# A change to a kernel

A Trainium2 kernel in Tile. Each change is traced through the code before it is run; then its result is given, and at the end why.

## The inputs

From the reference program:

~~~python
kernel_name = 'mk_gnn_ffn_d1_gnn_r8_7d8d88'
~~~

The reference program's inputs, by name, type and shape:

~~~text
x: float32 [1250, 512]
src: int32 [40000]
dst: int32 [40000]
L0_gnn_W1: float32 [512, 16]
L0_gnn_b1: float32 [16]
L0_gnn_W2: float32 [16, 512]
L0_gnn_b2: float32 [512]
L0_ffn_Wr: float32 [512, 8]
L0_ffn_br: float32 [8]
L0_ffn_W1: float32 [8, 512, 256]
L0_ffn_b1: float32 [8, 256]
L0_ffn_W2: float32 [8, 256, 512]
L0_ffn_b2: float32 [8, 512]
~~~

## The kernel

This version passes the check below.

~~~python
from contextlib import ExitStack
import concourse.bass as bass
import concourse.tile as tile
from concourse import mybir
from concourse.masks import make_identity
from concourse._compat import with_exitstack
F32 = mybir.dt.float32
F32R = mybir.dt.float32r
BF16 = mybir.dt.bfloat16
F16 = mybir.dt.float16
I32 = mybir.dt.int32
AF = mybir.ActivationFunctionType
ALU = mybir.AluOpType
AX = mybir.AxisListType
PSUM = bass.MemoryType.PSUM
DRAM = bass.MemoryType.DRAM
P = 125
NT = 10
N = P * NT
NCH = 320
BLOCKS = [(0, 128, 8), (128, 128, 12), (256, 64, 4)]
SPANS = [(0, 64, 6, 8), (64, 128, 8, 6), (128, 256, 12, 4), (256, 320, 4, 8)]
G = 16
ROFF = [0, 8, 20]
NREL = 24
PADL = 6
BW = 636
D = 512
KD = D // 128
F = 16
NE = 8
H = 256
EPS = 1e-5
LNC = [(0, 500), (500, 1000), (1000, 1250)]
C_R, C_W, C_M = F, F + NE, F + NE + F + 1
NA = C_M + 1
NS = 17
NS0 = 14
KZ = 66
NX = NA - C_R
NW = D + NX
@with_exitstack
def gnn_ffn_kernel(
    ctx: ExitStack,
    tc: tile.TileContext,
    x: bass.AP,
    xT: bass.AP,
    src: bass.AP,
    dst: bass.AP,
    g_w1: bass.AP,
    g_b1: bass.AP,
    g_w2: bass.AP,
    g_b2: bass.AP,
    f_wr: bass.AP,
    f_br: bass.AP,
    f_w1: bass.AP,
    f_b1: bass.AP,
    f_w2: bass.AP,
    f_b2: bass.AP,
    out: bass.AP,
):
    nc = tc.nc
    V = nc.vector
    A = nc.scalar
    MM = nc.tensor.matmul
    ctx.enter_context(tc.manual_schedule())
    ctx.enter_context(nc.allow_low_precision(reason="whole numbers, exact in their types"))
    const = ctx.enter_context(tc.tile_pool(name="const", bufs=1))
    dram = ctx.enter_context(tc.tile_pool(name="dram", bufs=1, space=DRAM))
    res = ctx.enter_context(tc.tile_pool(name="res", bufs=1))
    ps = ctx.enter_context(tc.tile_pool(name="ps", bufs=1, space=PSUM))
    build = ExitStack()
    wtile = const.tile([128, 512], BF16, name="wtile")
    V.memset(wtile, 0.0)
    act0 = const.tile([128, 1], F32, name="act0")
    V.memset(act0, 1.0)
    A.activation(act0, act0, AF.Sqrt)
    def keep_warm(dest, n):
        for _ in range(n):
            MM(dest, wtile[:, :128], wtile[:, :dest.shape[1]], start=True, stop=True)
    pwarm = ps.tile([128, 512], F32, name="pwarm", tag="A", bufs=3)
    keep_warm(pwarm, 11)
    idx = {}
    for name, a in (("src", src), ("dst", dst)):
        idx[name] = const.tile([128, 3, P], I32, name=f"idx_{name}")
        nc.sync.dma_start(idx[name][:, 0:2, :],
                          a[64 * P:].rearrange("(b q p) -> q b p", b=2, p=P))
        nc.sync.dma_start(idx[name][:, 2, :], a[:128 * P].rearrange("(q p) -> q p", p=P))
    wa = const.tile([128, KD, NA], F32, name="wa")
    w17 = res.tile([F + 1, D], F32, name="w17", tag="junk")
    nc.sync.dma_start(w17[:F], g_w2)
    nc.sync.dma_start(w17[F:], g_b2[None, :])
    nc.sync.dma_start(wa[:, :, :F], g_w1.rearrange("(k p) f -> p k f", p=128))
    nc.sync.dma_start(wa[:, :, C_R:C_W], f_wr.rearrange("(k p) e -> p k e", p=128))
    xs = res.tile([P, NT, D], F32, name="xs")
    xTs = res.tile([128, KD, N], F32, name="xTs", tag="xw")
    for name, T in (("T", 0), ("x", 0), ("T", 1), ("x", 1), ("x", 2), ("T", 2), ("x", 3), ("x", 4)):
        if name == "x":
            nc.sync.dma_start(xs[:, 2 * T:2 * T + 2, :],
                              x[250 * T:250 * T + 250].rearrange("(p j) d -> p j d", j=2))
        else:
            n0, n1 = LNC[T]
            nc.sync.dma_start(xTs[:, :, n0:n1], xT[:, :, n0:n1])
    w1 = res.tile([128, NE, KD, H], F32, name="w1")
    for e in range(NE):
        nc.sync.dma_start(w1[:, e], f_w1[e].rearrange("(k p) h -> p k h", p=128))
    ident = const.tile([128, 128], F32, name="ident")
    make_identity(nc, ident)
    identb = const.tile([128, 128], BF16, name="identb")
    A.copy(identb, ident)
    iota16 = const.tile([128, 128, G], BF16, name="iota16")
    nc.gpsimd.iota(iota16, pattern=[[1, 128], [0, G]], base=0, channel_multiplier=0,
                   allow_small_or_imprecise_dtypes=True)
    ones512 = const.tile([128, 128], F32, name="ones512")
    nc.gpsimd.memset(ones512, 1.0 / D)
    nc.gpsimd.memset(wa[:, :, C_M:], 1.0 / D)
    lim = const.tile([128, 3], F32, name="lim")
    nc.gpsimd.memset(lim[:, 1:2], 11.0)
    nc.gpsimd.memset(lim[:64, 0:1], 5.0)
    nc.gpsimd.memset(lim[64:, 0:1], 7.0)
    nc.gpsimd.memset(lim[:64, 2:3], 3.0)
    nc.gpsimd.memset(lim[64:, 2:3], 8192.0)
    one = const.tile([128, 1], F32, name="one")
    nc.gpsimd.memset(one, 1.0)
    eps = const.tile([128, 1], F32, name="eps")
    nc.gpsimd.memset(eps, EPS)
    onesb = const.tile([128, 128], BF16, name="onesb")
    nc.gpsimd.memset(onesb, 1.0)
    iota_x = const.tile([128, BW], F16, name="iota_x")
    nc.gpsimd.iota(iota_x, pattern=[[1, BW]], base=-PADL, channel_multiplier=0,
                   allow_small_or_imprecise_dtypes=True)
    iota_row = const.tile([128, 128], F32, name="iota_row")
    nc.gpsimd.iota(iota_row, pattern=[[1, 128]], base=0, channel_multiplier=0,
                   allow_small_or_imprecise_dtypes=True)
    iota_p = const.tile([128, 1], F32, name="iota_p")
    nc.gpsimd.iota(iota_p, pattern=[[0, 1]], base=0, channel_multiplier=1,
                   allow_small_or_imprecise_dtypes=True)
    iota_pi = const.tile([128, 1], I32, name="iota_pi")
    nc.gpsimd.iota(iota_pi, pattern=[[0, 1]], base=0, channel_multiplier=1)
    ta = const.tile([P, 2, NT], F32, name="ta")
    nc.gpsimd.iota(ta[:, 0].rearrange("p (T j) -> p T j", j=2), pattern=[[0, 5], [1, 2]],
                   base=1, channel_multiplier=2, allow_small_or_imprecise_dtypes=True)
    nc.gpsimd.iota(ta[:, 1].rearrange("p (T j) -> p T j", j=2), pattern=[[1, 5], [0, 2]],
                   base=0, channel_multiplier=0, allow_small_or_imprecise_dtypes=True)
    iota128 = const.tile([P, NS, NT], F32, name="iota128")
    nc.gpsimd.iota(iota128, pattern=[[128, NS], [0, NT]], base=0, channel_multiplier=0,
                   allow_small_or_imprecise_dtypes=True)
    gb1 = const.tile([P, F], F32, name="gb1")
    br = const.tile([P, NE], F32, name="br")
    wraw = const.tile([KZ, NW], F32, name="wraw")
    fbr = const.tile([3 * NE, H + D], F32, name="fbr")
    def late_loads():
        nc.sync.dma_start(gb1, g_b1[None, :].to_broadcast([P, F]))
        nc.sync.dma_start(br, f_br[None, :].to_broadcast([P, NE]))
        for i in range(4):
            nc.sync.dma_start(wraw[16 * i:16 * i + 16, :D], g_w2)
        nc.sync.dma_start(wraw[64:66, :D], g_b2[None, :].to_broadcast([2, D]))
        for i in range(3):
            nc.sync.dma_start(fbr[NE * i:NE * i + NE, :H], f_b1)
            nc.sync.dma_start(fbr[NE * i:NE * i + NE, H:], f_b2)
    def split_index(pool, i, name):
        half = pool.tile([128, 3, P], I32, name=f"half_{name}", tag=f"t0{name}")
        V.tensor_scalar(half, i, 1, None, op0=ALU.arith_shift_right)
        q = pool.tile([128, 3, P], I32, name=f"q_{name}", tag=f"t1{name}")
        V.tensor_scalar(q, half, 8389.0, None, op0=ALU.mult)
        par = pool.tile([128, 3, P], I32, name=f"par_{name}")
        V.tensor_scalar(par, i, 1, None, op0=ALU.bitwise_and)
        V.tensor_scalar(q, q, 20, None, op0=ALU.arith_shift_right)
        return half, q, par
    def index_lo(pool, half, q, name):
        lo = pool.tile([128, 3, P], BF16, name=f"lo_{name}")
        V.scalar_tensor_tensor(lo, q, -float(P), half, op0=ALU.mult, op1=ALU.add)
        return lo
    def index_hi(pool, q, par, name):
        hi = pool.tile([128, 3, P], BF16, name=f"hi_{name}")
        V.scalar_tensor_tensor(hi, q, 2.0, par, op0=ALU.mult, op1=ALU.add)
        return hi
    def by_edge(pool, v, name, dt):
        p_ = ps.tile([P, NCH], v.dtype, name=f"pe_{name}", tag="m", bufs=3)
        for b in range(3):
            m0, n, _ = BLOCKS[b]
            nc.tensor.transpose(p_[:, m0:m0 + n], v[:n, b, :],
                                (identb if v.dtype == BF16 else ident)[:n, :n])
        v_ = pool.tile([P, NCH], dt, name=f"e_{name}")
        A.copy(v_, p_)
        return v_
    def bc(v, n=F):
        return v[:, :, None].to_broadcast([P, NT, n])
    phc = res.tile([P, NT, NA], F32, name="phc")
    ss = res.tile([P, NT], F32, name="ss")
    a2 = res.tile([P, NT, F + 1], F32, name="a2")
    V.memset(a2[:, :, F:], 1.0)
    x1 = res.tile([P, 2, NT], F32, name="x1")
    r1 = res.tile([P, 2, NT], F32, name="r1")
    sc = res.tile([P, NT], F32, name="sc")
    dinv = r1[:, 0]
    dinv2 = res.tile([P, NT], F32, name="dinv2")
    b1d = res.tile([P, NT, F], F32, name="b1d")
    Cp = build.enter_context(tc.tile_pool(name="Cp", bufs=1))
    C = [Cp.tile([128, 10 * W, n], BF16, name=f"C{b}") for b, (m0, n, W) in enumerate(BLOCKS)]
    B = [Cp.tile([n, BW], BF16, name=f"B{b}") for b, (m0, n, W) in enumerate(BLOCKS)]
    cnt = [Cp.tile([n, W // 2, 2], BF16, name=f"cnt{b}") for b, (m0, n, W) in enumerate(BLOCKS)]
    wk = build.enter_context(tc.tile_pool(name="wk", bufs=1))
    flag = wk.tile([1, 1], I32, name="flag")
    edges = ExitStack()
    ed = edges.enter_context(tc.tile_pool(name="ed", bufs=1))
    half, q, par = split_index(ed, idx["src"], "f")
    lo = index_lo(ed, half, q, "f")
    e_lo = by_edge(ed, lo, "lo", BF16)
    pw = ps.tile([128, KD, F + 1], F32, name="pw", tag="m", bufs=3)
    for k in range(KD):
        nc.tensor.transpose(pw[:, k, :], w17[:, k * 128:(k + 1) * 128], ident[:F + 1, :F + 1])
    A.copy(wa[:, :, C_W:C_M], pw)
    pc = ps.tile([128, C_M], F32, name="pc", tag="m", bufs=3)
    for k in range(KD):
        MM(pc, ones512, wa[:, k, :C_M], start=(k == 0), stop=(k == KD - 1))
    keep_warm(pwarm, 4)
    dmin = ed.tile([128, 3], I32, name="dmin")
    V.tensor_reduce(dmin, idx["dst"], axis=AX.X, op=ALU.min)
    dm2 = ed.tile([128, 3], I32, name="dm2")
    V.tensor_scalar(dm2, dmin, 1, None, op0=ALU.arith_shift_right)
    nd20 = ed.tile([128, 3], F32, name="nd20")
    V.tensor_scalar(nd20, dm2, -20.0, None, op0=ALU.mult)
    hi = index_hi(ed, q, par, "f")
    rel10 = ed.tile([128, 3, P], BF16, name="rel10")
    for b in range(3):
        A.activation(rel10[:, b], idx["dst"][:, b], AF.Identity, scale=10.0, bias=nd20[:, b:b + 1])
    cb = ed.tile([128, 3, P], BF16, name="cb")
    V.tensor_add(cb, rel10, hi)
    e_cb = by_edge(ed, cb, "cb", BF16)
    V.tensor_sub(wa[:, :, :C_M], wa[:, :, :C_M], pc[:, None, :].to_broadcast([128, KD, C_M]))
    olo = [ed.tile([P, 128, G], BF16, name=f"olo{i}") for i in range(2)]
    ocb = [ed.tile([P, 120, G], BF16, name=f"ocb{i}") for i in range(2)]
    for i in range(2):
        nc.gpsimd.memset(olo[i][:, P:, :], 0.0)
    nc.gpsimd.memset(C[0][:, 60:80, 0:64], 0.0)
    late_loads()
    groups = []
    for m0, m1, W, nb in SPANS:
        b = [i for i, (a, n, _) in enumerate(BLOCKS) if a <= m0 < a + n][0]
        groups += [(g, W, nb, b) for g in range(m0, m1, G)]
    def onehots(i):
        g, W, nb, b = groups[i]
        V.tensor_tensor(olo[i % 2][:, :P, :], e_lo[:, None, g:g + G].to_broadcast([P, P, G]),
                        iota16[:P, :P, :], op=ALU.is_equal)
        V.tensor_tensor(ocb[i % 2][:, :10 * W, :],
                        e_cb[:, None, g:g + G].to_broadcast([P, 10 * W, G]),
                        iota16[:P, :10 * W, :], op=ALU.is_equal)
    def counts(i, warm=0):
        g, W, nb, b = groups[i]
        for s in range(0, G, nb):
            n = min(nb, G - s)
            pb = ps.tile([128, n, 10 * W], F32, name=f"pb{g}_{s}", tag="A", bufs=3)
            if s == 0:
                keep_warm(pb.rearrange("p c n -> p (c n)"), warm)
            for c in range(n):
                MM(pb[:, c, :], olo[i % 2][:, :, s + c], ocb[i % 2][:, :10 * W, s + c],
                   start=True, stop=True)
            mo = g + s - BLOCKS[b][0]
            A.copy(C[b][:, :10 * W, mo:mo + n], pb.rearrange("p c n -> p n c"))
    xw = wk.tile([NA, N], F32, name="xw")
    phs = {}
    nx0 = ed.tile([P, NT], F32, name="nx0")
    for t in range(0, NT, 2):
        nc.gpsimd.tensor_scalar(nx0[:, t:t + 2], xs[:, t:t + 2, 0], -1.0, None, op0=ALU.mult)
    def ln_w1(i):
        c, k = divmod(i, KD)
        n0, n1 = LNC[c]
        if k == 0:
            phs[c] = ps.tile([NA, 512], F32, name=f"ph{c}", tag="ph")
        MM(phs[c][:, :n1 - n0], wa[:, k, :], xTs[:, k, n0:n1], start=(k == 0), stop=(k == KD - 1))
        if k == KD - 1:
            A.copy(xw[:, n0:n1], phs[c][:, :n1 - n0])
    def ln_turn():
        pt = ps.tile([P, NT, NA], F32, name="pt", tag="pa")
        for t in range(NT):
            nc.tensor.transpose(pt[:, t, :], xw[:, t * P:t * P + P], ident[:NA, :NA])
        A.copy(phc, pt)
    junk = res.tile([P, D], F32, name="junk", tag="junk")
    def ln_square(t):
        A.activation(junk, xs[:, t, :], AF.Square, bias=nx0[:, t:t + 1], accum_out=ss[:, t:t + 1])
    dm2f = ed.tile([128, 3], F32, name="dm2f")
    def count_rel(b, pcnt):
        m0, n, W = BLOCKS[b]
        ohr = ed.tile([P, W, n], BF16, name=f"ohr{b}", tag=("t0f", "ohr", "t1f")[b])
        V.tensor_tensor(
            ohr[:, :W, :n].rearrange("p w (g i) -> p w g i", i=G),
            e_rel[:, m0:m0 + n].rearrange("p (g i) -> p g i", i=G)[:, None].to_broadcast(
                [P, W, n // G, G]),
            iota16[:P, 0:10 * W:10, None, :].to_broadcast([P, W, n // G, G]), op=ALU.is_equal)
        for r in range(W):
            c = ROFF[b] + r
            MM(pcnt[:n, c:c + 1], ohr[:, r, :n], onesb[:P, :1], start=True, stop=True)
        A.copy(cnt[b].rearrange("p r j -> p (r j)"), pcnt[:n, ROFF[b]:ROFF[b] + W])
        V.tensor_scalar(B[b], iota_x[:n], dm2f[:n, b:b + 1], None, op0=ALU.is_equal)
    def window_ops(t):
        for b, (m0, n, W) in enumerate(BLOCKS):
            for r in range(W // 2):
                o = PADL + P * t - r
                yield b, r, B[b][:n, o:o + 128]
    def degree(pdeg, t):
        ops = list(window_ops(t))
        for i, (b, r, lhsT) in enumerate(ops):
            MM(pdeg[:, t, :], lhsT, cnt[b][:, r, :], start=(i == 0), stop=(i == len(ops) - 1))
    h3 = [wk.tile([P, NT, 3, F], BF16, name=f"h3_{i}") for i in range(2)]
    hf = wk.tile([P, NT, F], F32, name="hf")
    rest = wk.tile([P, NT, F], F32, name="rest")
    pa = {}
    y3s = {}
    JOBS = [(0, 0, 4), (0, 4, 8), (1, 0, 4), (1, 4, 8), (1, 8, 12), (2, 0, 4)]
    def first_parts():
        yield V.tensor_mul(h3[0][:, :, 0, :], phc[:, :, :F], bc(sc))
        yield V.tensor_mul(hf, phc[:, :, :F], bc(sc))
        yield V.tensor_sub(rest, hf, h3[0][:, :, 0, :])
        yield V.tensor_copy(h3[0][:, :, 1, :], rest)
        yield V.tensor_sub(h3[0][:, :, 2, :], rest, h3[0][:, :, 1, :])
    def window_sums(layer, q):
        b, r0, r1 = JOBS[q]
        n = BLOCKS[b][1]
        py = ps.tile([128, 10, 3, F], F32, name=f"py{layer}_{q}", tag="m", bufs=3)
        for r in range(r0, r1):
            for h in range(NT):
                MM(py[:n, r - r0].rearrange("p c f -> p (c f)"), C[b][:P, r * 10 + h, :],
                   h3[layer][:, h].rearrange("p c f -> p (c f)"), start=(h == 0),
                   stop=(h == NT - 1))
        return py
    def window_parts(layer, q, py):
        b, r0, r1 = JOBS[q]
        n, nr = BLOCKS[b][1], r1 - r0
        y = wk.tile([128, 4, F], F32, name=f"y{layer}_{q}", tag="y", bufs=2)
        y3 = wk.tile([128, 4, 3, F], BF16, name=f"y3{layer}_{q}", tag="y3", bufs=3)
        V.tensor_reduce(y[:n, :nr], py[:n, :nr].rearrange("p r c f -> p r f c"), axis=AX.X,
                        op=ALU.add)
        V.tensor_copy(y3[:n, :nr, 0, :], y[:n, :nr])
        V.tensor_sub(y[:n, :nr], y[:n, :nr], y3[:n, :nr, 0, :])
        V.tensor_copy(y3[:n, :nr, 1, :], y[:n, :nr])
        V.tensor_sub(y3[:n, :nr, 2, :], y[:n, :nr], y3[:n, :nr, 1, :])
        y3s[layer, q] = y3
    def combine(layer, q):
        b, r0, r1 = JOBS[q]
        n = BLOCKS[b][1]
        if q == 0:
            pa[layer] = ps.tile([128, 5, 2, 3, F], F32, name=f"pa{layer}", tag="pa")
        for r in range(r0, r1, 2):
            for t in range(5):
                o = PADL + P * t - r // 2
                MM(pa[layer][:, t].rearrange("p j c f -> p (j c f)"), B[b][:n, o:o + 128],
                   y3s[layer, q][:n, r - r0:r - r0 + 2].rearrange("p j c f -> p (j c f)"),
                   start=(q == 0 and r == r0 and t == 0), stop=False, skip_group_check=True)
    def loops(layer):
        MM(pa[layer].rearrange("p t j c f -> p (t j c f)"), identb[:P],
           h3[layer].rearrange("p t c f -> p (t c f)"), start=False, stop=True,
           skip_group_check=True)
        V.tensor_reduce(hf, pa[layer][:P].rearrange("p t j c f -> p (t j) f c"), axis=AX.X,
                        op=ALU.add)
    dm = ed.tile([P, NT], F32, name="dm")
    wid = ed.tile([128, 3], F32, name="wid")
    dmax = ed.tile([128, 3], F32, name="dmax")
    py = {}
    for i in range(len(groups)):
        onehots(i)
        if i == 0:
            for k in range(KD):
                ln_w1(k)
        counts(i)
        if i == 2:
            e_rel = by_edge(ed, rel10, "rel", BF16)
            V.tensor_copy(dm2f, dm2)
            V.tensor_reduce(dmax, idx["dst"], axis=AX.X, op=ALU.max)
            V.scalar_tensor_tensor(wid, dm2, -2.0, dmax, op0=ALU.mult, op1=ALU.add)
            V.tensor_tensor(wid, wid, lim, op=ALU.is_gt)
            pv = ps.tile([1, 3], F32, name="pv", tag="m", bufs=3)
            MM(pv, one, wid, start=True, stop=True)
        if i == 3:
            V.tensor_reduce(flag, pv, axis=AX.X, op=ALU.max)
        if 1 <= i <= 8:
            ln_w1(i + 3)
        if 1 <= i <= NT:
            ln_square(i - 1)
        if i in (3, 4, 5):
            if i == 3:
                pcnt = ps.tile([128, NREL], F32, name="pcnt", tag="m", bufs=3)
            count_rel(i - 3, pcnt)
        if i == 9:
            ln_turn()
        if 6 <= i <= 10:
            if i == 6:
                pdeg = ps.tile([128, 5, 2], F32, name="pdeg", tag="m", bufs=3)
            degree(pdeg, i - 6)
        if i == 11:
            V.tensor_scalar(x1[:, 0], pdeg[:P].rearrange("p t j -> p (t j)"), 1.0, None,
                            op0=ALU.add)
            V.tensor_add(dm, phc[:, :, C_M], nx0)
            V.tensor_mul(dm, dm, dm)
            V.scalar_tensor_tensor(ss, dm, -float(D), ss, op0=ALU.mult, op1=ALU.add)
            V.tensor_scalar(x1[:, 1], ss, 1.0 / D, EPS, op0=ALU.mult, op1=ALU.add)
            A.activation(r1, x1, AF.Sqrt)
        if i == 12:
            V.reciprocal(r1, r1)
            V.tensor_mul(sc, r1[:, 0], r1[:, 1])
            parts = first_parts()
            for _ in range(2):
                next(parts)
        if i == 13:
            for _ in parts:
                pass
        if 14 <= i <= 18:
            py[i - 14] = window_sums(0, i - 14)
        if 15 <= i <= 19:
            window_parts(0, i - 15, py[i - 15])
        if 16 <= i:
            combine(0, i - 16)
        if i == 16:
            V.tensor_mul(dinv2, dinv, dinv)
            V.tensor_mul(b1d, gb1[:, None, :].to_broadcast([P, NT, F]), bc(dinv))
    py[5] = window_sums(0, 5)
    combine(0, 4)
    window_parts(0, 5, py[5])
    combine(0, 5)
    loops(0)
    edges.close()
    w2 = res.tile([128, NE, 2, D], F32, name="w2", tag="xw")
    for e in range(NE):
        nc.sync.dma_start(w2[:, e], f_w2[e].rearrange("(m p) o -> p m o", p=128))
    V.tensor_mul(hf, hf, bc(dinv2))
    V.tensor_add(hf, hf, b1d)
    V.tensor_scalar(h3[1][:, :, 0, :], hf, 0.0, None, op0=ALU.max)
    V.scalar_tensor_tensor(rest, hf, 0.0, h3[1][:, :, 0, :], op0=ALU.max, op1=ALU.subtract)
    V.tensor_copy(h3[1][:, :, 1, :], rest)
    V.tensor_sub(h3[1][:, :, 2, :], rest, h3[1][:, :, 1, :])
    py = {0: window_sums(1, 0)}
    for q in range(6):
        if q < 5:
            py[q + 1] = window_sums(1, q + 1)
        window_parts(1, q, py[q])
        if q:
            combine(1, q - 1)
    combine(1, 5)
    loops(1)
    V.tensor_mul(a2[:, :, :F], hf, bc(dinv))
    def general_path():
        with ExitStack() as gs:
            ga = gs.enter_context(tc.tile_pool(name="ga", bufs=1))
            gw = gs.enter_context(tc.tile_pool(name="gw", bufs=2))
            eg = {}
            for name in ("src", "dst"):
                half, q, par = split_index(ga, idx[name], f"g{name}")
                lo = index_lo(ga, half, q, f"g{name}")
                hi = index_hi(ga, q, par, f"g{name}")
                eg[name] = (by_edge(ga, lo, f"glo{name}", F32),
                            by_edge(ga, hi, f"ghi{name}", F32))
            def onehots(name, m, dt):
                lo, hi = eg[name]
                o = gw.tile([P, P], dt, name=f"o{name}{m}", tag=f"o{name}{dt}")
                V.tensor_scalar(o, iota_row[:P, :P], lo[:, m:m + 1], None, op0=ALU.is_equal)
                oh = gw.tile([P, NT], dt, name=f"oh{name}{m}", tag=f"oh{name}{dt}")
                V.tensor_scalar(oh, iota_row[:P, :NT], hi[:, m:m + 1], None, op0=ALU.is_equal)
                return o, oh
            pdeg = ps.tile([P, NT], F32, name="gpdeg", tag="ph")
            for m in range(NCH):
                o, oh = onehots("dst", m, BF16)
                MM(pdeg, o, oh, start=(m == 0), stop=(m == NCH - 1))
            gd = ga.tile([P, NT], F32, name="gd")
            V.tensor_scalar(gd, pdeg, 1.0, None, op0=ALU.add)
            A.activation(gd, gd, AF.Sqrt)
            V.reciprocal(gd, gd)
            V.tensor_mul(sc, gd, r1[:, 1])
            hs = ga.tile([P, NT, F], F32, name="ghs")
            V.tensor_mul(hs, phc[:, :, :F], bc(sc))
            h3 = ga.tile([P, NT, 3, F], BF16, name="gh3")
            rest = ga.tile([P, NT, F], F32, name="grest")
            for layer in range(2):
                V.tensor_copy(h3[:, :, 0, :], hs)
                V.tensor_sub(rest, hs, h3[:, :, 0, :])
                V.tensor_copy(h3[:, :, 1, :], rest)
                V.tensor_sub(h3[:, :, 2, :], rest, h3[:, :, 1, :])
                acc = ps.tile([P, NT, F], F32, name=f"gacc{layer}", tag="pa")
                for m in range(NCH):
                    o, oh = onehots("src", m, BF16)
                    pT = ps.tile([P, P], BF16, name=f"pT{layer}_{m}", tag="m", bufs=3)
                    nc.tensor.transpose(pT, o, identb[:P, :P])
                    oT = gw.tile([P, P], BF16, name=f"oT{layer}_{m}", tag="oT")
                    A.copy(oT, pT)
                    pg = ps.tile([P, NT, 3 * F], F32, name=f"pg{layer}_{m}", tag="A", bufs=3)
                    MM(pg.rearrange("p t f -> p (t f)"), oT, h3.rearrange("p t c f -> p (t c f)"),
                       start=True, stop=True)
                    pick = gw.tile([P, NT, 3 * F], F32, name=f"pick{layer}_{m}", tag="pick")
                    V.tensor_mul(pick, pg, bc(oh, 3 * F))
                    msg = gw.tile([P, F], F32, name=f"msg{layer}_{m}", tag="msg")
                    V.tensor_reduce(msg, pick.rearrange("p t (c f) -> p f c t", c=3), axis=AX.XY,
                                    op=ALU.add)
                    od, odh = onehots("dst", m, F32)
                    put = gw.tile([P, NT, F], F32, name=f"put{layer}_{m}", tag="put")
                    V.tensor_mul(put, bc(odh), msg[:, None, :].to_broadcast([P, NT, F]))
                    MM(acc.rearrange("p t f -> p (t f)"), od, put.rearrange("p t f -> p (t f)"),
                       start=(m == 0), stop=(m == NCH - 1))
                V.tensor_add(hs, acc, hs)
                V.tensor_mul(hs, hs, bc(gd))
                if layer == 0:
                    V.tensor_add(hs, hs, gb1[:, None, :].to_broadcast([P, NT, F]))
                    V.scalar_tensor_tensor(hs, hs, 0.0, bc(gd), op0=ALU.max, op1=ALU.mult)
            V.tensor_copy(a2[:, :, :F], hs)
    general = nc.values_load(flag[0:1, 0:1], min_val=0, max_val=1)
    with tc.If(general > 0):
        general_path()
    build.close()
    rt = ctx.enter_context(tc.tile_pool(name="rt", bufs=1))
    fp = ctx.enter_context(tc.tile_pool(name="fp", bufs=2))
    dd = dram.tile([N, D], F32, name="dd")
    MASK = -4096
    def high(dest, v):
        V.tensor_scalar(dest.bitcast(I32), v.bitcast(I32), MASK, None, op0=ALU.bitwise_and)
    pwT = ps.tile([128, KD, KZ], F32, name="pwT", tag="m", bufs=3)
    for k in range(KD):
        nc.tensor.transpose(pwT[:, k, :], wraw[:, k * 128:(k + 1) * 128], ident[:KZ, :KZ])
    wT = rt.tile([128, KD, KZ], F32, name="wT")
    A.copy(wT, pwT)
    pwr = ps.tile([KZ, NX], F32, name="pwr", tag="m", bufs=3)
    for k in range(KD):
        MM(pwr, wT[:, k, :], wa[:, k, C_R:], start=(k == 0), stop=(k == KD - 1))
    A.copy(wraw[:, D:], pwr)
    isl = rt.tile([KZ, 3], F32, name="isl")
    isi = rt.tile([KZ, 2], I32, name="isi")
    V.tensor_scalar(isi[:, 0:1], iota_pi[:KZ], 4, None, op0=ALU.arith_shift_right)
    V.tensor_scalar(isi[:, 1:2], isi[:, 0:1], 1, None, op0=ALU.bitwise_and)
    V.tensor_scalar(isl[:, 0:1], iota_p[:KZ], 65.0, None, op0=ALU.is_equal)
    V.tensor_tensor(isl[:, 1:2], isl[:, 0:1], isi[:, 1:2], op=ALU.add)
    V.tensor_scalar(isl[:, 2:3], isl[:, 1:2], -1.0, 1.0, op0=ALU.mult, op1=ALU.add)
    wh = rt.tile([KZ, NW], F32, name="wh")
    high(wh, wraw)
    wl = rt.tile([KZ, NW], F32, name="wl")
    V.tensor_sub(wl, wraw, wh)
    V.tensor_scalar(wh, wh, isl[:, 2:3], None, op0=ALU.mult)
    wst = rt.tile([KZ, NW], F32R, name="wst")
    V.scalar_tensor_tensor(wst, wl, isl[:, 1:2], wh, op0=ALU.mult, op1=ALU.add)
    fbp = rt.tile([3 * NE, 3, H + D], BF16, name="fbp")
    fbx = rt.tile([3 * NE, H + D], F32, name="fbx")
    V.tensor_copy(fbp[:, 0], fbr)
    V.tensor_sub(fbx, fbr, fbp[:, 0])
    V.tensor_copy(fbp[:, 1], fbx)
    V.tensor_sub(fbp[:, 2], fbx, fbp[:, 1])
    isb = rt.tile([3 * NE, 4], F32, name="isb")
    V.tensor_scalar(isb[:, 0:1], iota_p[:3 * NE], float(NE), None, op0=ALU.is_ge)
    V.tensor_scalar(isb[:, 1:2], iota_p[:3 * NE], float(2 * NE), None, op0=ALU.is_ge)
    V.tensor_tensor(isb[:, 2:3], isb[:, 0:1], isb[:, 1:2], op=ALU.add)
    V.scalar_tensor_tensor(isb[:, 3:4], isb[:, 2:3], -float(NE), iota_p[:3 * NE], op0=ALU.mult,
                           op1=ALU.add)
    fb3 = rt.tile([3 * NE, H + D], BF16, name="fb3")
    fsel = rt.tile([3 * NE, 3], F32, name="fsel")
    V.tensor_scalar(fsel, iota_row[:3 * NE, :3], isb[:, 2:3], None, op0=ALU.is_equal)
    V.tensor_scalar(fb3, fbp[:, 0], fsel[:, 0:1], None, op0=ALU.mult)
    for i in (1, 2):
        V.scalar_tensor_tensor(fb3, fbp[:, i], fsel[:, i:i + 1], fb3, op0=ALU.mult, op1=ALU.add)
    reset = rt.tile([P, NE, NT], BF16, name="reset")
    V.memset(reset, 1.0)
    V.memset(reset[:, :, 0:1], 0.0)
    tri = rt.tile([P, 128], BF16, name="tri")
    V.tensor_scalar(tri, iota_row[:P], iota_p[:P], -1.0, op0=ALU.is_le, op1=ALU.mult)
    ones9 = rt.tile([128, NE + 1], F32, name="ones9")
    V.memset(ones9, 1.0)
    nti = rt.tile([128, NE + 1], I32, name="nti")
    V.memset(nti, 0)
    z = rt.tile([P, NT, KZ], F32, name="z")
    V.memset(z[:, :, 64:66], 1.0)
    a2b = a2[:, :, None, :F].to_broadcast([P, NT, 2, F])
    zh = z[:, :, 0:32].rearrange("p t (i f) -> p t i f", i=2)
    V.tensor_scalar(zh.bitcast(I32), a2b.bitcast(I32), MASK, None, op0=ALU.bitwise_and)
    V.tensor_sub(z[:, :, 32:64].rearrange("p t (i f) -> p t i f", i=2), a2b, zh)
    zT = rt.tile([KZ, NT, P], F32R, name="zT")
    pax = ps.tile([P, NT, NX], F32, name="pax", tag="pa")
    for t0 in range(0, NT, 4):
        n = min(4, NT - t0)
        pz = ps.tile([KZ, 4, P], F32, name=f"pzT{t0}", tag="m", bufs=3)
        for i in range(n):
            nc.tensor.transpose(pz[:, i, :], z[:, t0 + i, :], ident[:P, :P])
        A.copy(zT[:, t0:t0 + n, :], pz[:, :n, :])
    for t in range(NT):
        MM(pax[:, t, :], zT[:, t, :], wst[:, D:], start=True, stop=True)
    for t in range(NT):
        po = ps.tile([P, D], F32, name=f"pz{t}", tag="A", bufs=3)
        MM(po, zT[:, t, :], wst[:, :D], start=True, stop=True)
        if t % 2 == 0:
            dt_ = fp.tile([P, 2, D], F32, name=f"dt{t}", tag="dt", bufs=3)
        A.copy(dt_[:, t % 2], po)
        if t % 2:
            T = t // 2
            nc.sync.dma_start(dd[250 * T:250 * T + 250].rearrange("(p j) d -> p j d", j=2), dt_)
        if t == 4:
            qf = rt.tile([P, NT, F + 1], F32, name="qf")
            V.scalar_tensor_tensor(qf, phc[:, :, C_W:C_M], 2.0, pax[:, :, NE:NE + F + 1],
                                   op0=ALU.mult, op1=ALU.add)
            lg = rt.tile([P, NT, NE], F32, name="lg")
            V.tensor_add(lg, pax[:, :, :NE], phc[:, :, C_R:C_W])
            V.tensor_mul(qf, qf, a2)
            sd = rt.tile([P, NT], F32, name="sd")
            V.tensor_reduce(sd, qf, axis=AX.X, op=ALU.add)
            V.tensor_add(sd, sd, ss)
            A.activation(sd, sd, AF.Sqrt, scale=1.0 / D, bias=eps[:P])
    bs = rt.tile([P, NT, NE], F32, name="bs")
    V.tensor_mul(bs, br[:, None, :].to_broadcast([P, NT, NE]), bc(sd, NE))
    V.tensor_add(lg, lg, bs)
    best = rt.tile([P, NT], F32, name="best")
    V.tensor_reduce(best, lg, axis=AX.X, op=ALU.max)
    key = rt.tile([P, NT, NE], F32, name="key")
    V.tensor_tensor(key, lg, bc(best, NE), op=ALU.is_equal)
    V.scalar_tensor_tensor(key, key, -float(NE), iota_row[:P, None, :NE].to_broadcast([P, NT, NE]),
                           op0=ALU.mult, op1=ALU.add)
    V.tensor_reduce(best, key, axis=AX.X, op=ALU.min)
    mask = rt.tile([P, NE, NT], BF16, name="mask")
    V.tensor_tensor(mask.rearrange("p e t -> p t e"), key, bc(best, NE), op=ALU.is_equal)
    run = rt.tile([P, NE, NT], BF16, name="run")
    V.tensor_tensor_scan(run.rearrange("p e t -> p (e t)"), reset.rearrange("p e t -> p (e t)"),
                         mask.rearrange("p e t -> p (e t)"), 0.0, op0=ALU.mult, op1=ALU.add)
    pn = ps.tile([128, NE], F32, name="pn", tag="m", bufs=3)
    MM(pn, onesb[:P], run[:, :, NT - 1], start=True, stop=True)
    prk = ps.tile([128, NE, NT], F32, name="prk", tag="m", bufs=3)
    MM(prk.rearrange("p e t -> p (e t)"), onesb[:P], run.rearrange("p e t -> p (e t)"),
       start=True, stop=False)
    MM(prk.rearrange("p e t -> p (e t)"), tri, mask.rearrange("p e t -> p (e t)"),
       start=False, stop=True)
    ni = rt.tile([128, NE], I32, name="ni")
    V.tensor_scalar(ni, pn, 127.0, None, op0=ALU.add)
    V.tensor_scalar(nti[:, 1:], ni, 7, None, op0=ALU.arith_shift_right)
    base = rt.tile([128, NE + 1], F32, name="base")
    V.tensor_tensor_scan(base, ones9, nti, 0.0, op0=ALU.mult, op1=ALU.add)
    slot = rt.tile([P, NE, NT], F32, name="slot")
    V.scalar_tensor_tensor(slot, base[:P, :NE, None].to_broadcast([P, NE, NT]), 128.0, prk[:P],
                           op0=ALU.mult, op1=ALU.add)
    V.tensor_mul(slot, slot, mask)
    sl = rt.tile([P, NT], F32, name="sl")
    V.tensor_reduce(sl, slot.rearrange("p e t -> p t e"), axis=AX.X, op=ALU.add)
    sli = rt.tile([P, 2, NT], I32, name="sli")
    V.tensor_copy(sli[:, 0], sl)
    V.tensor_scalar(sli[:, 1], sli[:, 0], 127, None, op0=ALU.bitwise_and)
    slb = rt.tile([P, NT], BF16, name="slb")
    V.tensor_copy(slb, sli[:, 1])
    V.tensor_sub(sl, sl, sli[:, 1])
    ohr = rt.tile([P, 128, NT], BF16, name="ohr")
    V.tensor_tensor(ohr, slb[:, None, :].to_broadcast([P, 128, NT]), iota16[:P, :, :NT],
                    op=ALU.is_equal)
    oht = rt.tile([P, NS, NT], F32, name="oht")
    V.tensor_tensor(oht, sl[:, None, :].to_broadcast([P, NS, NT]), iota128, op=ALU.is_equal)
    tv = rt.tile([P, 2, NS, NT], BF16, name="tv")
    for i in range(2):
        V.tensor_mul(tv[:, i], oht, ta[:, i, None, :].to_broadcast([P, NS, NT]))
    ptk = ps.tile([128, 2, NS], F32, name="ptk", tag="m", bufs=3)
    for t in range(NT):
        MM(ptk.rearrange("p a s -> p (a s)"), ohr[:, :, t],
           tv[:, :, :, t].rearrange("p a s -> p (a s)"), start=(t == 0), stop=(t == NT - 1))
    ge = rt.tile([128, NS, NE], F32, name="ge")
    V.tensor_tensor(ge, iota_row[:, :NS, None].to_broadcast([128, NS, NE]),
                    base[:, None, 1:].to_broadcast([128, NS, NE]), op=ALU.is_ge)
    ej = rt.tile([128, NS], F32, name="ej")
    V.tensor_reduce(ej, ge, axis=AX.X, op=ALU.add)
    tk = rt.tile([128, 2, NS], F32, name="tk")
    V.tensor_copy(tk, ptk)
    tok = rt.tile([128, NS], F32, name="tok")
    V.scalar_tensor_tensor(tok, tk[:, 1], 250.0, tk[:, 0], op0=ALU.mult, op1=ALU.add)
    gix = rt.tile([128, NS], I32, name="gix")
    V.tensor_scalar(gix, tok, -1.0, 0.0, op0=ALU.add, op1=ALU.max)
    V.tensor_scalar(ej, ej, float(NE - 1), None, op0=ALU.min)
    eji = rt.tile([1, NS + 3], I32, name="eji")
    V.tensor_copy(eji[:, :NS], ej[0:1])
    V.tensor_copy(eji[:, NS:NS + 1], base[0:1, NE:])
    bsel = rt.tile([3 * NE, NS, 128], BF16, name="bsel")
    bs0 = rt.tile([3 * NE, NS], BF16, name="bs0")
    V.tensor_scalar(bs0, ej[:3 * NE], isb[:, 3:4], None, op0=ALU.is_equal)
    A.copy(bsel, bs0[:, :, None].to_broadcast([3 * NE, NS, 128]))
    emp = rt.tile([128, NS], F32, name="emp")
    V.tensor_scalar(emp, tok, 0.0, 8192.0, op0=ALU.is_equal, op1=ALU.mult)
    six = rt.tile([128, NS], I32, name="six")
    V.scalar_tensor_tensor(six, tok, -1.0, emp, op0=ALU.add, op1=ALU.add)
    scatters = []
    S = {}
    def gather(j):
        for name, a in (("xg", x), ("dg", dd)):
            S[name, j] = fp.tile([128, D], F32, name=f"{name}{j}", tag=name,
                                 bufs=5 if name == "xg" else 3)
            nc.gpsimd.indirect_dma_start(
                out=S[name, j], out_offset=None, in_=a,
                in_offset=bass.IndirectOffsetOnAxis(ap=gix[:, j:j + 1], axis=0))
    def norm_a(j):
        xg = S["xg", j]
        mu = fp.tile([128, 2], F32, name=f"mu{j}", tag="mu", bufs=3)
        V.scalar_tensor_tensor(xg, xg, 1.0, S["dg", j], op0=ALU.mult, op1=ALU.add,
                               accum_out=mu[:, 0:1])
        V.tensor_scalar(mu[:, 1:2], mu[:, 0:1], -1.0 / D, None, op0=ALU.mult)
        jk = fp.tile([128, D], F32, name=f"jk{j}", tag="jk")
        rs = fp.tile([128, 1], F32, name=f"rs{j}", tag="rs", bufs=3)
        A.activation(jk, xg, AF.Square, bias=mu[:, 1:2], accum_out=rs)
        A.activation(rs, rs, AF.Sqrt, scale=1.0 / D, bias=eps)
        S["mu", j], S["rs", j] = mu, rs
    def norm_b(j):
        rs = S["rs", j]
        V.reciprocal(rs, rs)
        xn = fp.tile([128, D], F32, name=f"xn{j}", tag="xn")
        V.tensor_scalar(xn, S["xg", j], S["mu", j][:, 1:2], rs, op0=ALU.add, op1=ALU.mult)
        S["xn", j] = xn
    def turn_x(j):
        pt = ps.tile([128, KD, 128], F32, name=f"pt{j}", tag="A", bufs=3)
        for k in range(KD):
            nc.tensor.transpose(pt[:, k, :], S["xn", j][:, k * 128:(k + 1) * 128], ident)
        S["xnT", j] = fp.tile([128, KD, 128], F32, name=f"xnT{j}", tag="xnT")
        A.copy(S["xnT", j], pt)
    def layer1(j):
        S["e", j] = e = nc.tensor.value_load(eji[0:1, j:j + 1], min_val=0, max_val=NE - 1)
        p1 = ps.tile([128, H], F32, name=f"p1{j}", tag="m", bufs=3)
        MM(p1, bsel[:, j, :], fb3[:, :H], start=True, stop=False)
        for k in range(KD):
            MM(p1, S["xnT", j][:, k, :], w1[:, bass.ds(e, 1), k, :], start=False,
               stop=(k == KD - 1))
        S["h", j] = fp.tile([128, H], F32, name=f"h{j}", tag="h")
        A.activation(S["h", j], p1, AF.Relu)
    def turn_h(j):
        p_ = ps.tile([128, 2, 128], F32, name=f"ph{j}", tag="m", bufs=3)
        for m in range(2):
            nc.tensor.transpose(p_[:, m, :], S["h", j][:, m * 128:(m + 1) * 128], ident)
        S["hT", j] = fp.tile([128, 2, 128], F32, name=f"hT{j}", tag="hT")
        A.copy(S["hT", j], p_)
    def layer2(j):
        p2 = ps.tile([128, D], F32, name=f"p2{j}", tag="A", bufs=3)
        MM(p2, bsel[:, j, :], fb3[:, H:], start=True, stop=False)
        for m in range(2):
            MM(p2, S["hT", j][:, m, :], w2[:, bass.ds(S["e", j], 1), m, :], start=False,
               stop=(m == 1))
        ot = fp.tile([128, D], F32, name=f"ot{j}", tag="ot", bufs=3)
        V.tensor_add(ot, S["xg", j], p2)
        s_ = nc.gpsimd.indirect_dma_start(
            out=out, out_offset=bass.IndirectOffsetOnAxis(ap=six[:, j:j + 1], axis=0),
            in_=ot, in_offset=None, bounds_check=N - 1, oob_is_err=False)
        for o in scatters:
            tc.declare_no_dep(s_.ins, o.ins, reason="rows of other tokens")
        scatters.append(s_)
    def ffn(j0, j1):
        def on(f, j):
            if j0 <= j < j1:
                f(j)
        for j in range(j0 - 4, j1):
            on(gather, j + 4)
            on(norm_a, j + 3)
            on(norm_b, j + 2)
            on(turn_x, j + 1)
            on(turn_h, j)
            on(layer1, j + 1)
            on(layer2, j)
    ffn(0, NS0)
    more = nc.values_load(eji[0:1, NS:NS + 1], min_val=0, max_val=NS)
    with tc.If(more > NS0):
        ffn(NS0, NS)
_INS = [
    "x", "xT", "src", "dst", "L0_gnn_W1", "L0_gnn_b1", "L0_gnn_W2", "L0_gnn_b2", "L0_ffn_Wr",
    "L0_ffn_br", "L0_ffn_W1", "L0_ffn_b1", "L0_ffn_W2", "L0_ffn_b2",
]
def kernel(**inputs):
    import numpy as np
    import concourse.bacc as bacc
    from concourse.bass_utils import run_bass_kernel_spmd
    nc = bacc.Bacc("TRN2", target_bir_lowering=False, num_devices=1)
    x = np.asarray(inputs["x"]).reshape(5, P, 2, KD, 128)
    inputs = dict(inputs, xT=x.transpose(4, 3, 0, 2, 1).reshape(128, KD, NT * P))
    arrays, args = {}, []
    for name in _INS:
        a = np.ascontiguousarray(inputs[name])
        arrays[f"in_{name}"] = a
        args.append(nc.dram_tensor(f"in_{name}", a.shape, mybir.dt.from_np(a.dtype),
                                   kind="ExternalInput").ap())
    out = nc.dram_tensor("out", (N, D), F32, kind="ExternalOutput").ap()
    with tile.TileContext(nc) as tc:
        gnn_ffn_kernel(tc, *args, out)
    r = run_bass_kernel_spmd(nc, [arrays], core_ids=[0])
    return r.results[0]["out"]
~~~

## The check

Each version is built for the chip and then run in the instruction-level simulator with its race detector on. The run must end, and the outputs must be finite and agree with the reference within bounds. A version can fail by a data race, a semaphore race, a deadlock, NaN or inf, wrong values, a read of memory that it has not written, or a refusal by the build. The simulator fills memory that was never written with NaN and refuses most reads of bytes that still belong to an earlier tile. Tile gives a tile its slot at its first write; tiles of one tag take their slots in the order in which the code first writes them, while other ready work may be reordered; a deadlock over slots is found when the kernel is built.

## Change 1, to the kernel above

~~~diff
--- before.py
+++ after.py
@@ -239,13 +239,26 @@
     for m0, m1, W, nb in SPANS:
         b = [i for i, (a, n, _) in enumerate(BLOCKS) if a <= m0 < a + n][0]
         groups += [(g, W, nb, b) for g in range(m0, m1, G)]
-    def onehots(i):
+    chains = []
+    def step(n):
+        for _ in range(n):
+            while chains:
+                c = chains.pop(0)
+                try:
+                    next(c)
+                except StopIteration:
+                    continue
+                chains.append(c)
+                break
+    def onehots(i, n):
         g, W, nb, b = groups[i]
         V.tensor_tensor(olo[i % 2][:, :P, :], e_lo[:, None, g:g + G].to_broadcast([P, P, G]),
                         iota16[:P, :P, :], op=ALU.is_equal)
+        step(n)
         V.tensor_tensor(ocb[i % 2][:, :10 * W, :],
                         e_cb[:, None, g:g + G].to_broadcast([P, 10 * W, G]),
                         iota16[:P, :10 * W, :], op=ALU.is_equal)
+        step(n)
     def counts(i, warm=0):
         g, W, nb, b = groups[i]
         for s in range(0, G, nb):
@@ -306,14 +319,24 @@
     hf = wk.tile([P, NT, F], F32, name="hf")
     rest = wk.tile([P, NT, F], F32, name="rest")
     pa = {}
-    y3s = {}
     JOBS = [(0, 0, 4), (0, 4, 8), (1, 0, 4), (1, 4, 8), (1, 8, 12), (2, 0, 4)]
-    def first_parts():
+    def first_parts(pdeg):
+        yield V.tensor_scalar(x1[:, 0], pdeg[:P].rearrange("p t j -> p (t j)"), 1.0, None,
+                              op0=ALU.add)
+        yield V.tensor_add(dm, phc[:, :, C_M], nx0)
+        yield V.tensor_mul(dm, dm, dm)
+        yield V.scalar_tensor_tensor(ss, dm, -float(D), ss, op0=ALU.mult, op1=ALU.add)
+        V.tensor_scalar(x1[:, 1], ss, 1.0 / D, EPS, op0=ALU.mult, op1=ALU.add)
+        yield A.activation(r1, x1, AF.Sqrt)
+        yield V.reciprocal(r1, r1)
+        yield V.tensor_mul(sc, r1[:, 0], r1[:, 1])
         yield V.tensor_mul(h3[0][:, :, 0, :], phc[:, :, :F], bc(sc))
         yield V.tensor_mul(hf, phc[:, :, :F], bc(sc))
         yield V.tensor_sub(rest, hf, h3[0][:, :, 0, :])
         yield V.tensor_copy(h3[0][:, :, 1, :], rest)
         yield V.tensor_sub(h3[0][:, :, 2, :], rest, h3[0][:, :, 1, :])
+        yield V.tensor_mul(dinv2, dinv, dinv)
+        yield V.tensor_mul(b1d, gb1[:, None, :].to_broadcast([P, NT, F]), bc(dinv))
     def window_sums(layer, q):
         b, r0, r1 = JOBS[q]
         n = BLOCKS[b][1]
@@ -327,16 +350,16 @@
     def window_parts(layer, q, py):
         b, r0, r1 = JOBS[q]
         n, nr = BLOCKS[b][1], r1 - r0
-        y = wk.tile([128, 4, F], F32, name=f"y{layer}_{q}", tag="y", bufs=2)
+        y = wk.tile([128, 4, F], F32, name=f"y{layer}_{q}", tag="y", bufs=3)
         y3 = wk.tile([128, 4, 3, F], BF16, name=f"y3{layer}_{q}", tag="y3", bufs=3)
-        V.tensor_reduce(y[:n, :nr], py[:n, :nr].rearrange("p r c f -> p r f c"), axis=AX.X,
-                        op=ALU.add)
-        V.tensor_copy(y3[:n, :nr, 0, :], y[:n, :nr])
-        V.tensor_sub(y[:n, :nr], y[:n, :nr], y3[:n, :nr, 0, :])
-        V.tensor_copy(y3[:n, :nr, 1, :], y[:n, :nr])
-        V.tensor_sub(y3[:n, :nr, 2, :], y[:n, :nr], y3[:n, :nr, 1, :])
-        y3s[layer, q] = y3
-    def combine(layer, q):
+        yield V.tensor_reduce(y[:n, :nr], py[:n, :nr].rearrange("p r c f -> p r f c"), axis=AX.X,
+                              op=ALU.add)
+        yield V.tensor_copy(y3[:n, :nr, 0, :], y[:n, :nr])
+        yield V.tensor_sub(y[:n, :nr], y[:n, :nr], y3[:n, :nr, 0, :])
+        yield V.tensor_copy(y3[:n, :nr, 1, :], y[:n, :nr])
+        yield V.tensor_sub(y3[:n, :nr, 2, :], y[:n, :nr], y3[:n, :nr, 1, :])
+        combine(layer, q, y3)
+    def combine(layer, q, y3):
         b, r0, r1 = JOBS[q]
         n = BLOCKS[b][1]
         if q == 0:
@@ -345,7 +368,7 @@
             for t in range(5):
                 o = PADL + P * t - r // 2
                 MM(pa[layer][:, t].rearrange("p j c f -> p (j c f)"), B[b][:n, o:o + 128],
-                   y3s[layer, q][:n, r - r0:r - r0 + 2].rearrange("p j c f -> p (j c f)"),
+                   y3[:n, r - r0:r - r0 + 2].rearrange("p j c f -> p (j c f)"),
                    start=(q == 0 and r == r0 and t == 0), stop=False, skip_group_check=True)
     def loops(layer):
         MM(pa[layer].rearrange("p t j c f -> p (t j c f)"), identb[:P],
@@ -356,13 +379,14 @@
     dm = ed.tile([P, NT], F32, name="dm")
     wid = ed.tile([128, 3], F32, name="wid")
     dmax = ed.tile([128, 3], F32, name="dmax")
-    py = {}
     for i in range(len(groups)):
-        onehots(i)
+        onehots(i, 1 if i < 14 else 2)
         if i == 0:
-            for k in range(KD):
-                ln_w1(k)
+            ln_w1(0)
+            ln_w1(1)
         counts(i)
+        for k in {0: (2,), 1: (3, 4)}.get(i, (i + 3,) if i <= 8 else ()):
+            ln_w1(k)
         if i == 2:
             e_rel = by_edge(ed, rel10, "rel", BF16)
             V.tensor_copy(dm2f, dm2)
@@ -373,8 +397,6 @@
             MM(pv, one, wid, start=True, stop=True)
         if i == 3:
             V.tensor_reduce(flag, pv, axis=AX.X, op=ALU.max)
-        if 1 <= i <= 8:
-            ln_w1(i + 3)
         if 1 <= i <= NT:
             ln_square(i - 1)
         if i in (3, 4, 5):
@@ -388,36 +410,13 @@
                 pdeg = ps.tile([128, 5, 2], F32, name="pdeg", tag="m", bufs=3)
             degree(pdeg, i - 6)
         if i == 11:
-            V.tensor_scalar(x1[:, 0], pdeg[:P].rearrange("p t j -> p (t j)"), 1.0, None,
-                            op0=ALU.add)
-            V.tensor_add(dm, phc[:, :, C_M], nx0)
-            V.tensor_mul(dm, dm, dm)
-            V.scalar_tensor_tensor(ss, dm, -float(D), ss, op0=ALU.mult, op1=ALU.add)
-            V.tensor_scalar(x1[:, 1], ss, 1.0 / D, EPS, op0=ALU.mult, op1=ALU.add)
-            A.activation(r1, x1, AF.Sqrt)
-        if i == 12:
-            V.reciprocal(r1, r1)
-            V.tensor_mul(sc, r1[:, 0], r1[:, 1])
-            parts = first_parts()
-            for _ in range(2):
-                next(parts)
-        if i == 13:
-            for _ in parts:
-                pass
-        if 14 <= i <= 18:
-            py[i - 14] = window_sums(0, i - 14)
-        if 15 <= i <= 19:
-            window_parts(0, i - 15, py[i - 15])
-        if 16 <= i:
-            combine(0, i - 16)
-        if i == 16:
-            V.tensor_mul(dinv2, dinv, dinv)
-            V.tensor_mul(b1d, gb1[:, None, :].to_broadcast([P, NT, F]), bc(dinv))
-    py[5] = window_sums(0, 5)
-    combine(0, 4)
-    window_parts(0, 5, py[5])
-    combine(0, 5)
+            chains.append(first_parts(pdeg))
+        for q in {15: (0,), 16: (1, 2), 17: (3,), 18: (4,), 19: (5,)}.get(i, ()):
+            chains.append(window_parts(0, q, window_sums(0, q)))
+    step(99)
     loops(0)
+    pwarm = ps.tile([128, 512], F32, name="pwarm1", tag="A", bufs=3)
+    keep_warm(pwarm, 12)
     edges.close()
     w2 = res.tile([128, NE, 2, D], F32, name="w2", tag="xw")
     for e in range(NE):
@@ -428,14 +427,10 @@
     V.scalar_tensor_tensor(rest, hf, 0.0, h3[1][:, :, 0, :], op0=ALU.max, op1=ALU.subtract)
     V.tensor_copy(h3[1][:, :, 1, :], rest)
     V.tensor_sub(h3[1][:, :, 2, :], rest, h3[1][:, :, 1, :])
-    py = {0: window_sums(1, 0)}
     for q in range(6):
-        if q < 5:
-            py[q + 1] = window_sums(1, q + 1)
-        window_parts(1, q, py[q])
-        if q:
-            combine(1, q - 1)
-    combine(1, 5)
+        chains.append(window_parts(1, q, window_sums(1, q)))
+        step(4)
+    step(99)
     loops(1)
     V.tensor_mul(a2[:, :, :F], hf, bc(dinv))
     def general_path():
~~~

### Trace

1. Hunks in order.
 - `chains`/`step(n)`: a round-robin over Python generators. `onehots(i, n)` calls `step(n)` after each of its two compares.
 - `first_parts(pdeg)`: now 14 yields, touching `x1`, `dm`, `ss`, `r1`, `sc`, `h3[0]`, `hf`, `rest`, `dinv2`, `b1d`.
 - `window_parts`: a generator with 5 yields that then calls `combine`. Tag "y" goes from 2 to 3 bufs; tag "y3" stays at 3.
 - `combine` takes `y3` as an argument.
 - Main loop: `ln_w1` placement moves, and jobs 0..5 are appended at i = 15..19. `step(99)` follows.
 - `pwarm1`: 12 matmuls in tag "A".
 - Layer 1: append, then `step(4)` per job, then `step(99)`.

2. `ln_w1` placement. Trip 0 gives 0, 1, then 2. Trip 1 gives 3, 4. Trips 2..8 give 5..11. That is 12 calls in order, the last at i=8, and `ln_turn()` is at i=9. In each chunk `start=(k == 0)` opens the group and k=3 copies it out before the next `ph` tile. The `xw` columns are complete before the transposes.

3. Is `h3[0]` complete before the first `window_sums(0, 0)`? The chain F is appended at the end of i=11. Trips 12 and 13 give 2 steps each, and trips 14 and 15 give 4 each, so 12 by the end of `onehots(15, 2)`. Counting yields: x1, dm, dm, ss, Sqrt (with the x1[:,1] write), reciprocal, sc, h3 part 0, hf, rest, h3 part 1, h3 part 2. Yield 12 is the last h3 write, so all three parts are traced before job 0's matmuls. This fits with nothing to spare.

4. Are the counts in `C` complete? Block 0 is groups 0..7, block 1 is 8..15, block 2 is 16..19. Jobs 0 (i=15) and 1 (i=16) read C[0]. Job 2 is at i=16, after `counts(15)`. Job 5 is at i=19, after `counts(19)`. Each read follows its writers. `C[0][:, 60:80, 0:64]` is still zeroed by the memset.

5. `pdeg` is finished at i=10 and read by F's first yield at i=12. `phc` comes from i=9. `ss` receives `ln_square(9)` at i=10. `dm` is assigned before the loop runs, so the closure finds it. `gb1` is loaded by `late_loads`.

6. Now the round robin, with Wq(k) meaning k yields done.
 - End of i=15: [F(12), W0(0)].
 - i=16: F13, W0 1; F14, W0 2. Append W1, W2: [F, W0(2), W1, W2].
 - i=17: F ends, W0 3, W1 1; then W2 1, W0 4. Append W3: [W1(1), W2(1), W0(4), W3(0)].
 - i=18: W1 2, W2 2; then W0 5, W3 1. Append W4: [W1(2), W2(2), W0(5), W3(1), W4(0)].
 - i=19: W1 3, W2 3; then W0 resumes, runs `combine(0, 0, y3)` and ends; W3 2; W4 1. Append W5: [W1(3), W2(3), W3(2), W4(1), W5(0)].

7. Does tag "m" with 3 slots hold? py0 is reduced at i=16 before py1 and py2 are written. py1 and py2 are reduced at i=17 before py3. py3 is reduced at i=18 before py4, and py4 at i=19 before py5. At most two are unread when another begins, so "m" is fine.

8. Does tag "y" with 3 slots hold? A `y` tile lives from yield 1 (`tensor_reduce`) to yield 5 (the last `tensor_sub(y3[..., 2, :], y[...], ...)`). W0, W1 and W2 take the three slots by i=17. W3's reduce at i=18 comes directly after W0's yield 5, so slot 0 is free. At i=19 W4's reduce is traced while W1 and W2 are at 3 yields and W3 is at 2. Their tiles are all still to be read: W1's remaining `V.tensor_copy(y3[:n, :nr, 1, :], y[:n, :nr])` and last subtract come only in `step(99)`. Four live tiles meet three slots. W4's reduce is a Vector instruction and must wait for y0_1's last reader, also a Vector instruction placed behind it.

9. Can that later reader go first? The kernel enters `tc.manual_schedule()`, which by its name keeps the written order on each engine, and the code interleaves its chains by hand on that footing. The Trainium skill states that the Vector queue is strict FIFO. An instruction in front, waiting for one behind it on the same queue, never starts. If ready work could be moved ahead, W1's copy and subtract could free the slot; the printed code does not show the builder's treatment of the context.

10. Tag "y3" independently. A tile lives from yield 2 to its `combine`. W1 and W2 took slots at i=18, and W3 took W0's after W0's combine at i=19. In `step(99)` the order is W1 4, W2 4, W3 3, W4 2. W4's yield 2 writes a fourth tile while W1's combine comes only two rounds later, after W1 5. That is the same cycle again, through the PE reads of `y3`.

11. Layer 1 with `step(4)`. q=0: W0 4. q=1: W0 5, W1 1, W0 combines, W1 2, W1 3. q=2: W1 4, W2 1, W1 5, W2 2. q=3: W1 combines, W2 3, W3 1, W2 4, W3 2. q=4: W2 5, W3 3, W4 1, W2 combines, W3 4. q=5: W4 2, W3 5, W5 1, W4 3. Never more than three `y` or `y3` tiles are live, so this part is sound.

12. Accumulation in `pa`. W0 combines first in both layers, and only its first matmul has `start=True`. Its tile is 480 fp32, or 1920 bytes, one bank. The other combines add or overwrite correctly in any order. `loops` follows `step(99)`.

13. `pwarm1` goes to tag "A" after every `pb` has been copied out. It reads `wtile`, which is zeroed, and nobody reads its output. No hazard there.

14. Weighing. Data flow, PSUM slots and accumulation order close. The slot counts of "y" and then "y3" in layer 0 do not: W4's reduce at i=19 needs a fourth slot whose release stands behind it on the same queue. This would be found at build as a slot deadlock, ahead of any value check. The forecast is a deadlock; the remaining doubt is whether ready work may pass the blocked reduce.

Verdict before the run: it deadlocks (chance of passing: 17 in 100).

### Result

The version deadlocked.

~~~text
DeadlockException: Deadlock detected!
Tile y0_4_1135 (needed by I-1137, InstTensorReduce from kernel.py::355) is waiting for a slot of tag 'y' of pool 'wk' (bufs=3); all of that tag's slots are held by y0_1_981, y0_2_985, y0_3_1055.
If the tiles on a line above must be live at the same time, raise bufs= for their tag or give some of them another tag.
  line 763, in kernel: with tile.TileContext(nc) as tc:
~~~

## Trying a fix

Step 8 found the fault: y0_4 waits while y0_1, y0_2 and y0_3 hold all three slots. Step 10 names the same slip for y3. In step(99), y0_5 and later y30_5 each make five live tiles in the written order, so bufs=5 gives both tags room.

~~~diff
--- before.py
+++ after.py
@@ -351,6 +351,6 @@
         b, r0, r1 = JOBS[q]
         n, nr = BLOCKS[b][1], r1 - r0
-        y = wk.tile([128, 4, F], F32, name=f"y{layer}_{q}", tag="y", bufs=3)
-        y3 = wk.tile([128, 4, 3, F], BF16, name=f"y3{layer}_{q}", tag="y3", bufs=3)
+        y = wk.tile([128, 4, F], F32, name=f"y{layer}_{q}", tag="y", bufs=5)
+        y3 = wk.tile([128, 4, 3, F], BF16, name=f"y3{layer}_{q}", tag="y3", bufs=5)
         yield V.tensor_reduce(y[:n, :nr], py[:n, :nr].rearrange("p r c f -> p r f c"), axis=AX.X,
                               op=ALU.add)
~~~

Jobs 1 to 5 can now hold five tiles of each tag, and job 0 has released its own before job 3 writes. Layer 1 needs at most three. The patch adds 512 bytes for y and 768 for y3 per partition. By rough count the pools then reach about 206 KiB of the usable 208, so SBUF space is the main risk. The order of writes and accumulation is unchanged, so a pass is likely. Chance of passing: 88 in 100.

The patched version passed the check.

The run confirms that the build orders the instructions and the outputs agree in the simulator; the patched version was not run on a chip. It does not show that five slots of each tag are the least, since both were raised together and `y3` was never tested alone. The patch cures the fault for the check and keeps every overlap, giving up 1280 bytes per partition. Rotating over fewer open chains in `step` is another place to mend.

## Why change 1 failed

When all of a tag's slots are held, a tile that needs one waits for the last use of a tile that holds one. The message names the waiting tile `y0_4` and its three holders; that Vector takes its queue in strict FIFO comes from the Trainium skill. The slot of `y0_1` is free only after job 1's last subtract, which stands behind job 4's reduce on that queue. Before the change `window_parts` issued its five operations together, so each `y` tile's last reader stood ahead of the next job's reduce. The `y3` tiles follow the same rule, through the matmuls of `combine`.

On a chip. The build stops while the instructions are being ordered, so no program exists and nothing reaches a chip.

The trace in hindsight. Step 8 decided it, on the counts of step 6. Step 9 leaned on the name of `tc.manual_schedule()`, whose treatment by the builder is not printed; the result settles that the blocked reduce was not passed by job 1's later operations. Step 10's second fault, on `y3`, was not reached by the failing run. The patched version has room for it by count. Step 11's count for layer 1 also recomputes.

To carry over. When straight-line code becomes round-robin generators that share a tile tag, write out the queue trip by trip and count tiles between first write and last read, to the end of the final drain. Compare the peak with `bufs=`, and where it is higher check that at least one held slot's last reader does not stand, by queue order, by data or through any other tie such as another tile's wait for a slot, behind the write that needs a slot.
